# A change to a kernel

A Trainium2 kernel in raw Bass. Each change is traced through the code before it is run; then its result is given, and at the end why.

## The inputs

From the reference program:

~~~python
kernel_name = 'mk_xattn_ffn_d4_seqx_r8_81bec6'
~~~

The reference program's inputs, by name, type and shape:

~~~text
x: float32 [32, 128, 128]
ctx_1024: float32 [32, 128, 128]
fside_Bx16_0: float32 [32, 16]
mask_BxS2_if0: int32 [32, 128]
L0_xattn_w_q: float32 [128, 128]
L0_xattn_b_q: float32 [128]
L0_xattn_w_k: float32 [128, 128]
L0_xattn_b_k: float32 [128]
L0_xattn_w_v: float32 [128, 128]
L0_xattn_b_v: float32 [128]
L0_xattn_w_out: float32 [128, 128]
L0_xattn_b_out: float32 [128]
L0_ffn_w_freq_real: float32 [128, 128]
L0_ffn_w_freq_imag: float32 [128, 128]
L0_ffn_bias: float32 [128]
L1_xattn_Wk: float32 [128, 128]
L1_xattn_bk: float32 [128]
L1_xattn_Wv: float32 [128, 128]
L1_xattn_bv: float32 [128]
L1_xattn_Wq: float32 [128, 128]
L1_xattn_bq: float32 [128]
L1_xattn_Woff: float32 [80, 128]
L1_xattn_boff: float32 [80]
L1_xattn_Wo: float32 [128, 128]
L1_xattn_bo: float32 [128]
L1_ffn_gate_w: float32 [8, 128]
L1_ffn_w_up: float32 [8, 384, 128]
L1_ffn_w_down: float32 [8, 128, 192]
L1_ffn_sg_gate: float32 [192, 128]
L1_ffn_sg_up: float32 [192, 128]
L1_ffn_sg_down: float32 [128, 192]
L2_xattn_ln1_w: float32 [128]
L2_xattn_ln1_b: float32 [128]
L2_xattn_ln2_w: float32 [128]
L2_xattn_ln2_b: float32 [128]
L2_xattn_Wq: float32 [128, 1024]
L2_xattn_Wkv: float32 [128, 2048]
L2_xattn_Wout: float32 [1024, 128]
L2_ffn_router_w: float32 [128, 8]
L2_ffn_router_b: float32 [8]
L2_ffn_w1: float32 [8, 128, 1024]
L2_ffn_w2: float32 [8, 512, 128]
L3_xattn_Wq: float32 [128, 128]
L3_xattn_bq: float32 [128]
L3_xattn_Wk: float32 [128, 128]
L3_xattn_bk: float32 [128]
L3_ffn_gate_w: float32 [64, 128]
L3_ffn_gate_bias: float32 [64]
L3_ffn_Wg: float32 [64, 88, 128]
L3_ffn_Wu: float32 [64, 88, 128]
L3_ffn_Wd: float32 [64, 128, 88]
L3_ffn_Sg: float32 [176, 128]
L3_ffn_Su: float32 [176, 128]
L3_ffn_Sd: float32 [128, 176]
~~~

## The kernel

This version passes the check below. Parts that the changes do not touch are left out, as marked.

~~~python
from contextlib import ExitStack
import numpy as np
import concourse.bass as bass
from concourse import mybir
F32 = mybir.dt.float32
BF16 = mybir.dt.bfloat16
I32 = mybir.dt.int32
U16 = mybir.dt.uint16
U32 = mybir.dt.uint32
ALU = mybir.AluOpType
ACT = mybir.ActivationFunctionType
X = mybir.AxisListType.X
ds = bass.ds
P = 128
B = 32
GB = 4
G = B // GB
GT = GB * P
# ... lines 19 to 21 left out
H = 16
# ... lines 23 to 26 left out
    def __init__(self, sem, per, earlier=0):
        self.sem, self.per, self.credit = sem, per, per + 1 + earlier
    def at(self, g, n):
        return g * self.per + (self.credit + n)
# ... lines 31 to 39 left out
def run_sequences(eng, step, chain=None, links=0):
    c = lambda g: (Chain(eng, chain, g, links),) if chain else ()
    with eng.Fori(0, G - 1) as g:
        cs = c(g)
        for b in range(1, GB + 1):
            step(g, b, *cs)
    cs = c(G - 1)
    for b in range(1, GB):
        step(G - 1, b, *cs)
def more(g, b):
    return not isinstance(g, int) or g * GB + b < B
# ... lines 51 to 62 left out
    def take(self, n, dt=F32):
        words = n if dt == F32 else (n + 1) // 2
        assert self.used + words <= self.words, (self.used, words, self.words)
        at = self.words - self.used - words if self.from_end else self.used
        v = self.tensor[:, at:at + words]
        self.used += words
        return v if dt == F32 else v.bitcast(dt)
# ... lines 70 to 73 left out
        self.psum = ctx.enter_context(nc.psum_tensor("psum", [P, 8 * 512], F32))
        self.bank = [self.psum[:, i * 512:(i + 1) * 512] for i in range(8)]
# ... lines 76 to 89 left out
    def shared_counter(self, name, per, loops, credit=CREDIT):
        if name not in self.shared_sems:
            self.shared_sems[name] = [self.sem(name), 0]
            if credit:
                self.credits.append(Counter(self.shared_sems[name][0], credit - 1))
        entry = self.shared_sems[name]
        c = Counter(entry[0], per)
        c.credit = credit + entry[1]
        entry[1] += per * loops
        return c
def take_stats(core, b):
    return core.nc.vector.bn_stats(core.ln_stat[:, ds(b * 6, 6)], core.x[:, ds(b * P, P)]).then_inc(core.ln_sems[0], 1)
def layernorm(core, src, start, dst_t, t_scale=None, t_bias=None, taken=False, twice=False, buffers=None):
# ... lines 103 to 113 left out
    st = stat.rearrange("p (b s) -> p b s", s=6)
# ... lines 115 to 124 left out
    def dve_moments(v):
        v.wait_ge(stats_done, (n + 1) * B)
        nc.vector.tensor_tensor(mean, st[:, :, 1], st[:, :, 4], ALU.add).then_inc(chain, 1)
        nc.vector.tensor_tensor(delta, st[:, :, 1], st[:, :, 4], ALU.subtract).then_inc(chain, 1)
        nc.vector.tensor_tensor(dev, st[:, :, 2], st[:, :, 5], ALU.add).then_inc(chain, 1)
# ... lines 130 to 164 left out
    def act(a):
        with a.Fori(0, G) as g:
            for half in range(2):
                a.wait_ge(turned.sem, turned.at(g, half + 1))
                out = dst_t[:, ds(g * GT + half * 2 * P, 2 * P)]
                if t_scale is None:
                    ins = nc.scalar.activation(out, core.bank[half][:, 0:2 * P], ACT.Copy)
                else:
                    ins = nc.scalar.activation(out, core.bank[half][:, 0:2 * P], ACT.Identity,
                                               bias=t_bias, scale=t_scale)
                ins.then_inc(copied.sem, 1)
    return dict(dve=dve, dve_stats=dve_stats, dve_moments=dve_moments, dve_normalise=dve_normalise,
                pool=pool, pe=pe, act=act), (copied.sem, copied.at(G, 0))
def stage_attention0(core, arena, start):
    nc, d, bank = core.nc, core.dram, core.bank
    DH, QUADS = P // H, H // GB
    SCALE = 1.0 / DH ** 0.5
    xnT, ctxT, x = core.xnT, core.ctxT, core.x
# ... lines 183 to 189 stand in the diff
    vm = arena.take(GB * H * 40)
    ones = arena.take(P)
    nm = arena.take(2 * H)
    nm2 = [arena.take(P, BF16) for _ in range(2)]
    nmT = [arena.take(P, BF16) for _ in range(2)]
    pT = [arena.take(GT) for _ in range(2 * QUADS)]
    rsum = arena.take(P)
    aoT = arena.take(P)
    w_in = core.sem("a0_w_in")
# ... lines 199 to 205 stand in the diff
    mx = core.shared_counter("att_mx", GB * QUADS, G)
    nms = core.shared_counter("att_nms", GB, G)
    nmt = core.shared_counter("att_nmt", GB, G)
    nmc = core.shared_counter("att_nmc", GB, G)
    st = core.shared_counter("att_st", GB * QUADS, G)
    ex = core.shared_counter("att_ex", GB * QUADS, G)
    av = core.shared_counter("att_av", GB, G)
    aon = core.shared_counter("att_aon", GB, G)
# ... lines 214 to 216 left out
    def load(s):
        s.dma_start(w, d["a0_w"]).then_inc(w_in, 16)
        s.dma_start(bqk, d["a0_bqk"]).then_inc(w_in, 16)
        s.dma_start(core.bias_all, d["bias_rows"]).then_inc(w_in, 16)
        s.dma_start(core.bf16_all.bitcast(U16), d["consts_bf16"]).then_inc(w_in, 16)
        s.dma_start(ctxT[:, :], d["ctxT"]).then_inc(w_in, 16)
    def pool(p):
        nc.gpsimd.memset(vm, 0.0).then_inc(ones_set, 1)
        nc.gpsimd.memset(ones, 0.0).then_inc(ones_set, 1)
        p.wait_ge(ones_set, 2)
        for r in range(4):
# ... lines 228 to 246 stand in the diff
    def dve(v):
# ... lines 248 to 253 stand in the diff
            for t in range(QUADS):
                nc.vector.tensor_reduce(n[:, t * 4:t * 4 + 4], bank[t][:, :].rearrange("p (h k) -> p h k", h=4),
                                        X, ALU.max, negate=True).then_inc(mx.sem, 1)
        def split_max(g, b, c):
            n = nm[:, b % 2 * H:b % 2 * H + H]
            v.wait_ge(nmt.sem, nmt.at(g, b - 1))
            v.wait_ge(mx.sem, mx.at(g, (b + 1) * QUADS))
            parts = nm2[b % 2].rearrange("p (j s h) -> p j s h", s=2, h=H)
            every = n.unsqueeze(1).to_broadcast([P, 4, H])
            c.link(nc.vector.tensor_copy(parts[:, :, 0, :], every))
            nc.vector.tensor_tensor(parts[:, :, 1, :], every, parts[:, :, 0, :], ALU.subtract).then_inc(nms.sem, 1)
# ... lines 265 to 267 left out
            v.wait_ge(yd.sem, yd.at(g, b))
            nc.vector.tensor_tensor(aoT, bank[6][:, 0:P], rsum, ALU.mult).then_inc(aon.sem, 1)
        def update(g, b):
            v.wait_ge(yd.sem, yd.at(g, b + 1))
            xs = x[:, ds((g * GB + b) * P, P)]
            nc.vector.tensor_tensor(xs, xs, bank[6][:, 2 * P:3 * P], ALU.add).then_inc(xd.sem, 1)
        def stats(g, b):
            v.wait_ge(xd.sem, xd.at(g, b + 1))
            take_stats(core, g * GB + b)
# ... lines 277 to 289 stand in the diff
        step(0, 0, c)
        run_sequences(v, step, chain, c.n)
        normalise(G - 1, GB - 1, Chain(v, chain, G - 1, chain.per - 1))
        update(G - 1, GB - 1)
        stats(G - 1, GB - 1)
    def pe(t):
        fns["pe"](t)
        t.wait_ge(w_in, 80)
        t.wait_ge(ln_sem, ln_n)
        def rows(j):
# ... lines 300 to 306 stand in the diff
                    ins = nc.tensor.matmul(bank[j][:, r * P:(r + 1) * P], qm[b % GB][rows(j), r * P:(r + 1) * P],
                                           kT[rows(j), b % GB * P:(b % GB + 1) * P], start=True, stop=True)
                    if r == 3:
                        ins.then_inc(nat.sem, 1)
        def turn_max(g, b):
# ... lines 312 to 318 stand in the diff
            quads = (2 * pair, 2 * pair + 1)
            for q in quads:
                nc.tensor.matmul(bank[4 + q % 2], kT[rows(q), b % GB * P:(b % GB + 1) * P], qm[b % GB][rows(q), :],
                                 start=True, stop=False)
            for r in range(4):
                for q in quads:
                    h = q * 4 + r
                    ins = nc.tensor.matmul(bank[4 + q % 2][:, r * P:(r + 1) * P],
                                           core.sel_head[rows(q), h * P:(h + 1) * P], nmT[b % 2][rows(q), :],
                                           start=False, stop=r == 3)
                    if r == 3:
                        ins.then_inc(st.sem, 1)
        def weigh(g, b):
            t.wait_ge(ex.sem, ex.at(g, (b + 1) * QUADS))
            t.wait_ge(ones_set, 6)
            t.wait_ge(aon.sem, aon.at(g, b))
            t.wait_ge(xd.sem, xd.at(g, b))
            for part in range(2):
                for r in range(4):
                    for q in range(QUADS):
                        weights = ones[:, r * 32:(r + 1) * 32] if part else \
                            vm[:, (b % GB * QUADS + q) * 160 + r * 32:(b % GB * QUADS + q) * 160 + (r + 1) * 32]
                        ins = nc.tensor.matmul(bank[6][rows(q), part * P:(part + 1) * P], weights,
                                               pT[b % 2 * QUADS + q][:, r * P:(r + 1) * P], start=r == 0, stop=r == 3)
            ins.then_inc(av.sem, 1)
        def project_out(g, b):
            t.wait_ge(aon.sem, aon.at(g, b + 1))
            nc.tensor.matmul(bank[6][:, 2 * P:3 * P], aoT, wo, start=True, stop=False)
            nc.tensor.matmul(bank[6][:, 2 * P:3 * P], core.ones_row, core.bias["a0_out"], start=False, stop=True) \
# ... lines 348 to 354 stand in the diff
            t.wait_ge(ct.sem, ct.at(g, b + 1))
            nc.tensor.matmul(bank[7][:, 3 * P:4 * P], cT[:, b % GB * P:(b % GB + 1) * P], wv, start=True, stop=False)
# ... lines 357 to 383 stand in the diff
        a.wait_ge(ones_set, 6)
        def copy_max(g, b):
            a.wait_ge(nmt.sem, nmt.at(g, b + 1))
            a.wait_ge(st.sem, st.at(g, (b - 1) * QUADS))
            nc.scalar.activation(nmT[b % 2], bank[7][:, 0:P // 2].bitcast(BF16), ACT.Copy).then_inc(nmc.sem, 1)
        def exps(g, b, pair):
            a.wait_ge(st.sem, st.at(g, b * QUADS + 2 * pair + 2))
            for q in (2 * pair, 2 * pair + 1):
                a.wait_ge(av.sem, av.at(g, b - 1))
                nc.scalar.activation(pT[b % 2 * QUADS + q], bank[4 + q % 2], ACT.Exp, scale=SCALE).then_inc(ex.sem, 1)
        def copy_qkv(g, b):
# ... lines 395 to 403 stand in the diff
            nc.scalar.activation(out, bank[7][:, 3 * P:4 * P].rearrange("p (h e) -> p h e", h=H), ACT.Copy).then_inc(qkv.sem, 1)
        def step(g, b):
            exps(g, b, 0)
            copy_qkv(g, b + 2)
            exps(g, b, 1)
            if more(g, b + 1):
                copy_max(g, b + 1)
        copy_qkv(0, 0)
# ... lines 412 to 414 left out
        run_sequences(a, step)
    return dict(load=load, pool=pool, dve=dve, pe=pe, act=act), [(xd.sem, xd.at(G, 0))]
def stage_fourier_ffn(core, arena, start):
    nc, d, bank = core.nc, core.dram, core.bank
# ... lines 419 to 423 left out
    xT = arena.take(GT)
    fns, ln_done = layernorm(core, x, start, dst_t=xnT, taken=True)
    w_in = core.sem("f0_w_in")
# ... lines 427 to 432 left out
    def pool(p):
        fns["pool"](p)
        p.wait_ge(*ln_done)
        with p.Fori(0, G) as g:
            for half in range(2):
                p.wait_ge(yd.sem, yd.at(g, half - 1))
                nc.gpsimd.tensor_copy(xT[:, half * 2 * P:(half + 1) * 2 * P],
                                      xnT[:, ds(g * GT + half * 2 * P, 2 * P)]).then_inc(ct.sem, 1)
    def pe(t):
# ... lines 442 to 451 left out
        with t.Fori(0, G) as g:
            for half in range(2):
                t.wait_ge(ct.sem, ct.at(g, half + 1))
                t.wait_ge(xd.sem, xd.at(g, half - 1))
                for b in range(2):
                    out = bank[2 + half][:, b * P:(b + 1) * P]
                    nc.tensor.matmul(out, xT[:, (half * 2 + b) * P:(half * 2 + b + 1) * P], m, start=True, stop=False)
                    ins = nc.tensor.matmul(out, core.ones_row, core.bias["ffn0"], start=False, stop=True)
# ... lines 460 to 466 left out
    def dve(v):
        fns["dve"](v)
        with v.Fori(0, G) as g:
            for half in range(2):
                v.wait_ge(yd.sem, yd.at(g, half + 1))
                xs = x[:, ds(g * GT + half * 2 * P, 2 * P)]
# ... lines 473 to 477 left out
def run_lagged(step, eng, chain=None, links=0):
    c = lambda g: (Chain(eng, chain, g, links),) if chain else ()
    with eng.Fori(0, G - 2) as g:
        cs = c(g)
        for b in range(2, GB + 2):
            step(g, b, *cs)
        assert not chain or cs[0].n == links + chain.per, (cs[0].n, links, chain.per)
    cs = c(G - 2)
    for b in range(2, 2 * GB + 2):
        step(G - 2, b, *cs)
def stage_attention1(core, arena, start):
    nc, d, bank = core.nc, core.dram, core.bank
    x, xnT, ctxT = core.x, core.xnT, core.ctxT
    NK, DH = 5, P // H
# ... lines 492 to 504 left out
    qpT, qn = arena.take(GT), arena.take(GT)
    cT = arena.take(GT)
# ... lines 507 to 510 left out
    kvs = [arena.take(3 * GT, BF16) for _ in range(2)]
# ... lines 512 to 521 left out
    w_in, set_, pre = core.sem("a1_w_in"), core.sem("a1_set"), core.sem("a1_pre")
# ... lines 523 to 569 left out
    def pool(p):
        for sem, n in start:
# ... lines 572 to 583 left out
        def split_kv(g, b):
            p.wait_ge(kvd.sem, kvd.at(g, b + 1))
            k4 = parts(b)
            nc.gpsimd.tensor_tensor(k4[:, 1, 0], kvr, ones[:, 0:1].to_broadcast([P, 2 * P]), ALU.mult).then_inc(kvl.sem, 1)
            p.wait_ge(kvl.sem, kvl.at(g, 2 * b + 1))
            nc.gpsimd.tensor_tensor(k4[:, 2, 0], kvr, k4[:, 1, 0], ALU.subtract).then_inc(kvl.sem, 1)
        def step(g, b):
            if more(g, b + 2):
                turn_in(g, b + 2)
            if more(g, b + 1):
                split_kv(g, b + 1)
# ... lines 595 to 599 left out
        run_lagged(step, p)
# ... lines 601 to 607 left out
    def pe(t):
# ... lines 609 to 615 left out
        def project_q(g, b):
            nc.tensor.matmul(bank[6], wq, xnT[:, ds((g * GB + b) * P, GT)], start=True, stop=True).then_inc(qpj.sem, 1)
        def offsets(g, b):
            t.wait_ge(qpc.sem, qpc.at(g, b // GB + 1))
            for i in range(GB):
                out = bank[6][:, i * R:(i + 1) * R]
                nc.tensor.matmul(out, qpT[:, i * P:(i + 1) * P], woff, start=True, stop=False)
                ins = nc.tensor.matmul(out, core.ones_row, core.bias["a1_off"], start=False, stop=True)
# ... lines 624 to 629 left out
        def project_kv(g, b):
# ... lines 631 to 633 left out
            nc.tensor.matmul(out, core.ones_row, core.bias["a1_kv"], start=False, stop=True).then_inc(kvp.sem, 1)
# ... lines 635 to 671 left out
        def project_out(g, b):
            t.wait_ge(cxc.sem, cxc.at(g, b + 1))
            nc.tensor.matmul(bank[7][:, P:2 * P], cxT, wo, start=True, stop=False)
            nc.tensor.matmul(bank[7][:, P:2 * P], core.ones_row, core.bias["a1_out"], start=False, stop=True) \
                .then_inc(yd.sem, 1)
        def step(g, b):
            if not more(g, b):
                t.wait_ge(xd.sem, xd.at(g, b - 2))
                turn_ctx(g, b - 2)
                project_out(g, b - 2)
                return
            for m in range(OCTS):
                n = b * OCTS + m
                if more(g, (n + 2) // OCTS):
                    places(g, n + 2)
                sample(g, n)
                if m == 1 and more(g, b + 1):
                    t.wait_ge(offr.sem, offr.at(g, (b + 2) // GB + 1) if more(g, b + 2) else offr.at(G, 0))
                    t.wait_ge(qnc.sem, qnc.at(g, (b + 1) // 2 + 1))
                    project_kv(g, b + 1)
                if m == 1 and b >= 2:
                    turn_ctx(g, b - 2)
                if m == 3 and b >= 2:
                    project_out(g, b - 2)
                if m == 4 and b % GB == 1 and more(g, b + 3):
                    t.wait_ge(kvd.sem, kvd.at(g, b + 2))
                    project_q(g, b + 3)
                if m == 4 and b % 2 == 0 and more(g, b + 2):
                    t.wait_ge(kvd.sem, kvd.at(g, b + 2))
                    turn_q(g, b + 2)
                if m == 5 and more(g, b + 1):
                    t.wait_ge(xd.sem, xd.at(g, b - 1))
                    turn_rows(g, b + 1)
                if m == 6 and b % GB == 1 and more(g, b + 3):
                    offsets(g, b + 3)
# ... lines 707 to 717 left out
        run_lagged(step, t)
    def act(a):
# ... lines 720 to 722 left out
        def copy_q(g, b):
            a.wait_ge(qpj.sem, qpj.at(g, b // GB + 1))
            nc.scalar.activation(qpT, bank[6], ACT.Identity, bias=bq).then_inc(qpc.sem, 1)
# ... lines 726 to 756 left out
        def step(g, b):
            if not more(g, b):
                if more(g, b - 1):
                    copy_values(g, b - 1, NK - 1)
                    exps(g, b - 1)
                copy_ctx(g, b - 2)
                return
            for m in range(OCTS):
                if m not in DVE_OCTS:
                    onehot(g, b * OCTS + m)
                if m == 1 and b:
                    copy_values(g, b - 1, NK - 1)
                if m == 3 and b >= 2:
                    copy_ctx(g, b - 2)
                if m == 3 and b:
                    exps(g, b - 1)
                if m in (3, 5, 7, 9):
                    copy_values(g, b, (m - 3) // 2)
                if m == 4 and more(g, b + 1):
                    high_part(g, b + 1)
                if m == 6 and b % GB == 1 and more(g, b + 3):
                    copy_q(g, b + 3)
                if m == 6 and b % 2 == 0 and more(g, b + 2):
                    copy_qn(g, b + 2)
                if m == 7 and more(g, b + 1):
                    copy_rows(g, b + 1)
# ... lines 783 to 788 left out
        run_lagged(step, a)
    def dve(v):
# ... lines 791 to 804 left out
        def spread(row, g, b):
            return row[:, ds(g * GB + b, GB)].unsqueeze(2).to_broadcast([P, GB, R])
        def wrap_turns(g, b, c):
            v.wait_ge(off.sem, off.at(g, b // GB + 1))
            nc.vector.tensor_tensor(v3(t_), v3(bank[6][:, 0:GB * R]),
                                    ref.unsqueeze(1).to_broadcast([P, GB, R]), ALU.add).then_inc(offr.sem, 1)
            v.wait_ge(offr.sem, offr.at(g, b // GB + 1))
            c.link(nc.vector.tensor_tensor(t_, t_, token.to_broadcast([P, GB * R]), ALU.add))
# ... lines 813 to 849 left out
        def key_products(g, b, k):
# ... lines 851 to 856 left out
            nc.vector.tensor_tensor(prod[:, k * 2 * P:(k + 1) * 2 * P].rearrange("p (i h e) -> p i h e", i=2, h=H), g4,
                                    q4.unsqueeze(1).to_broadcast([P, 2, H, DH]), ALU.mult).then_inc(kp.sem, 1)
        def scores(g, b, ch):
# ... lines 860 to 867 left out
            nc.vector.tensor_tensor(s3, s3, mxs.unsqueeze(1).to_broadcast([P, NK, H]), ALU.subtract) \
                .then_inc(scd.sem, 1)
        def weights(g, b, ch):
# ... lines 871 to 873 left out
            ch.link(nc.vector.scalar_tensor_tensor(by_head(pw), by_head(ee), 0.5,
                                                   sm.unsqueeze(1).to_broadcast([P, NK, H]), ALU.mult, ALU.mult))
            at = b % GB * 2 * R
            nc.vector.tensor_tensor(aw.rearrange("p (k i h) -> p k i h", i=2, h=H),
                                    w01[:, at:at + 2 * R].rearrange("p (k i h) -> p k i h", i=2, h=H),
                                    by_head(pw).unsqueeze(2).to_broadcast([P, NK, 2, H]), ALU.mult) \
                .then_inc(awd.sem, 1)
        def weigh_values(g, b):
            v.wait_ge(awd.sem, awd.at(g, b + 1))
            v.wait_ge(gc.sem, gc.at(g, (b + 1) * NK))
            nc.vector.tensor_tensor(pv.rearrange("p (r e) -> p r e", e=DH),
                                    gv[b % 2].rearrange("p (r e) -> p r e", e=DH),
                                    aw.unsqueeze(2).to_broadcast([P, 2 * R, DH]), ALU.mult).then_inc(vpd.sem, 1)
# ... lines 887 to 895 left out
        def step(g, b, c):
            if b and more(g, b - 1):
                key_products(g, b - 1, NK - 1)
                scores(g, b - 1, c)
            if not more(g, b):
                if more(g, b - 1):
                    weights(g, b - 1, c)
                    weigh_values(g, b - 1)
                update(g, b - 2)
                if more(g, b - 1):
                    sum_values(g, b - 1)
                return
            key_products(g, b, 0)
            if more(g, b + 1):
                rest_part(g, b + 1)
            if b:
                weights(g, b - 1, c)
            for m in DVE_OCTS[0:1]:
                onehot(g, b * OCTS + m)
            if b >= 2:
                update(g, b - 2)
            if b % GB == 3 and more(g, b + 1):
                place_rows(g, b + 1, c)
            key_products(g, b, 1)
            if b:
                weigh_values(g, b - 1)
            if b % GB == 2 and more(g, b + 2):
                wrap_rest(g, b + 2, c)
            key_products(g, b, 2)
            if b:
                sum_values(g, b - 1)
            for m in DVE_OCTS[1:2]:
                onehot(g, b * OCTS + m)
            if b % GB == 2 and more(g, b + 2):
                wrap_last(g, b + 2, c)
            key_products(g, b, 3)
            if b % GB == 0:
                cell_weights(g, b, c)
            if b % GB == 1 and more(g, b + 3):
                wrap_turns(g, b + 3, c)
            if b % GB == 2 and more(g, b + 2):
                cells(g, b + 2, c)
# ... lines 938 to 946 left out
        run_lagged(step, v, chain, c.n)
    return dict(load=load, sp=sp, pool=pool, dve=dve, pe=pe, act=act), [(xd.sem, xd.at(G, 0))]
def stage_attention2(core, arena, start):
    nc, d, bank = core.nc, core.dram, core.bank
    x, xnT = core.x, core.xnT
    DH = 64
    TILES = H * DH // P
# ... lines 954 to 959 left out
    qT = arena.take(TILES * GT)
    kT = arena.take(TILES * GT)
    cT = arena.take(GT)
# ... lines 963 to 965 left out
    pT = [[arena.take(GT) for _ in range(2)] for _ in range(2)]
# ... lines 967 to 969 left out
    def columns(t, b):
        return slice(t * GT + b % GB * P, t * GT + (b % GB + 1) * P)
    def heads(b, half, part):
        at = b % 2 * H + half * 8 + part * 4
        return slice(at, at + 4)
    def probs_of(b, half, part):
        at = (half * 2 + part) * GT
        return probs[b % 2][:, at:at + GT]
    w_in, ctx_in, gain_set = (core.sem(f"a2_{n}") for n in ("w_in", "ctx_in", "gain_set"))
    ln_x, x_done = layernorm(core, x, start, dst_t=xnT, t_scale=lnp[:, 2:3], t_bias=lnp[:, 3:4], taken=True, twice=True)
    ln_ctx, ctx_done = layernorm(core, nat_buf, [(ctx_in, 16), (w_in, 48)] + start, dst_t=cnT,
                                 t_scale=lnp[:, 0:1], t_bias=lnp[:, 1:2],
                                 buffers=(qT[:, 0:6 * B], qT[:, 6 * B:10 * B], qT[:, 10 * B:11 * B]))
# ... lines 983 to 986 left out
    vc = core.shared_counter("att_qkv", 2 * GB, G)
# ... lines 988 to 1004 left out
    def pool(p):
# ... lines 1006 to 1011 left out
        def normalise(g, b, half):
            p.wait_ge(inv.sem, inv.at(g, 2 * b + half + 1))
            rows3 = probs[b % 2][:, half * 2 * GT:(half + 1) * 2 * GT].rearrange("p (h k) -> p h k", k=P)
            at = b % 2 * H + half * 8
            nc.gpsimd.tensor_tensor(rows3, rows3, share[:, at:at + 8].unsqueeze(2).to_broadcast([P, 8, P]),
                                    ALU.mult).then_inc(norm.sem, 1)
        def step(g, b):
            normalise(g, b, 1)
            if more(g, b + 2):
                turn_in(g, b + 2)
            if more(g, b + 1):
                normalise(g, b + 1, 0)
# ... lines 1024 to 1027 left out
        run_sequences(p, step)
    def dve(v):
# ... lines 1030 to 1039 left out
        def scale_q(g, b, half):
            v.wait_ge(pj.sem, pj.at(g, 4 * b + (Q1 if half else Q0) + 1))
            for i in range(4):
                t = half * 4 + i
                col = (g * GB + b) * TILES + t
                at = t * GT + b % GB * P
                ins = nc.vector.tensor_scalar(qT[:, at:at + P], proj_bank[0][:, i * P:(i + 1) * P], gain[:, ds(col, 1)],
# ... lines 1047 to 1067 left out
        def step(g, b):
            if more(g, b + 1):
                row_max(g, b + 1, 0)
            invert(g, b, 1)
            copy_turned(g, b, 0)
            if more(g, b + 2):
                scale_q(g, b + 2, 0)
            if b:
                update(g, b - 1)
            if more(g, b + 1):
                invert(g, b + 1, 0)
            copy_turned(g, b, 1)
            if more(g, b + 1):
                row_max(g, b + 1, 1)
            if more(g, b + 2):
                scale_q(g, b + 2, 1)
# ... lines 1084 to 1091 left out
        run_sequences(v, step)
        update(G - 1, GB - 1)
    def pe(t):
# ... lines 1095 to 1099 left out
        def natural(g, b, half):
# ... lines 1101 to 1103 left out
            for i in range(4):
                at = columns(half * 4 + i, b)
                for part in range(2):
                    ins = nc.tensor.matmul(nat_bank[part][:, i * P:(i + 1) * P], qT[rows(part), at], kT[rows(part), at],
# ... lines 1108 to 1132 left out
        def project_v(g, b, half, queries):
# ... lines 1134 to 1138 left out
            nc.tensor.matmul(proj_bank[half], cT[:, b % GB * P:(b % GB + 1) * P], wv[:, half * GT:(half + 1) * GT],
                             start=True, stop=True).then_inc(vp.sem, 1)
        def weigh(g, b, half):
            t.wait_ge(pc.sem, pc.at(g, 4 * b + 2 * half + 2))
            t.wait_ge(vc.sem, vc.at(g, 2 * b + 2))
            t.wait_ge(aon.sem, aon.at(g, 2 * b + half))
            for i in range(4):
                for part in range(2):
                    at = b % GB * H * DH + (2 * (half * 4 + i) + part) * DH
                    ins = nc.tensor.matmul(bank[4][rows(part), i * P:(i + 1) * P], v_rows[:, at:at + DH],
                                           pT[half][part][:, i * P:(i + 1) * P], start=True, stop=True)
            ins.then_inc(av.sem, 1)
        def project_out(g, b):
            t.wait_ge(aon.sem, aon.at(g, 2 * b + 2))
            t.wait_ge(xd.sem, xd.at(g, b))
            for k in range(TILES):
                ins = nc.tensor.matmul(bank[7][:, 0:P], aoT[:, k * P:(k + 1) * P], wo[:, k * P:(k + 1) * P],
                                       start=k == 0, stop=k == TILES - 1)
            ins.then_inc(yd.sem, 1)
        def step(g, b):
            if more(g, b + 1):
                natural(g, b + 1, 0)
            turn(g, b, 0)
            if b:
                project_out(g, b - 1)
            if more(g, b + 2):
                project(g, b + 2, Q0, b + 1)
                project(g, b + 2, K0, b + 1)
            weigh(g, b, 0)
            turn(g, b, 1)
            if more(g, b + 1):
                natural(g, b + 1, 1)
            if more(g, b + 2):
                project(g, b + 2, Q1, b + 1)
                project(g, b + 2, K1, b + 1)
            weigh(g, b, 1)
            if more(g, b + 1):
                for half in range(2):
                    project_v(g, b + 1, half, b + 3 if more(g, b + 2) else 0)
# ... lines 1178 to 1186 left out
        run_sequences(t, step)
        project_out(G - 1, GB - 1)
    def act(a):
# ... lines 1190 to 1192 left out
        def copy_k(g, b, half):
            a.wait_ge(pj.sem, pj.at(g, 4 * b + (K1 if half else K0) + 1))
            out = kT.rearrange("p (t b k) -> p t b k", b=GB, k=P)[:, half * 4:half * 4 + 4, b % GB, :]
            nc.scalar.activation(out, proj_bank[1].rearrange("p (t k) -> p t k", k=P), ACT.Copy).then_inc(kc.sem, 1)
        def copy_v(g, b, half):
            a.wait_ge(vp.sem, vp.at(g, 2 * b + half + 1))
            at = b % GB * H * DH + half * GT
            nc.scalar.activation(v_rows[:, at:at + GT], proj_bank[half], ACT.Copy).then_inc(vc.sem, 1)
        def exps(g, b, half):
            a.wait_ge(mx.sem, mx.at(g, 2 * b + half + 1))
            a.wait_ge(tp.sem, tp.at(g, 4 * (b - 2) + 2 * half + 2))
            for part in range(2):
                cols = heads(b, half, part)
                for i in range(4):
                    ins = nc.scalar.activation(probs_of(b, half, part)[:, i * P:(i + 1) * P],
                                               nat_bank[part][:, i * P:(i + 1) * P], ACT.Exp,
                                               bias=nm[:, cols.start + i:cols.start + i + 1],
                                               accum_out=total[:, cols.start + i:cols.start + i + 1])
            ins.then_inc(ex.sem, 1)
        def copy_out(g, b, half):
            a.wait_ge(av.sem, av.at(g, 2 * b + half + 1))
            a.wait_ge(yd.sem, yd.at(g, b))
            nc.scalar.activation(aoT[:, half * GT:(half + 1) * GT], bank[4], ACT.Copy).then_inc(aon.sem, 1)
        def step(g, b):
            if b:
                copy_out(g, b - 1, 1)
            if more(g, b + 1):
                exps(g, b + 1, 0)
            if more(g, b + 2):
                copy_k(g, b + 2, 0)
            copy_out(g, b, 0)
            if more(g, b + 1):
                exps(g, b + 1, 1)
            if more(g, b + 2):
                copy_k(g, b + 2, 1)
            if more(g, b + 1):
                copy_v(g, b + 1, 0)
                copy_v(g, b + 1, 1)
# ... lines 1231 to 1239 left out
        run_sequences(a, step)
        copy_out(G - 1, GB - 1, 1)
    return dict(load=load, pool=pool, dve=dve, pe=pe, act=act), [(xd.sem, xd.at(G, 0))]
def attention3(core, arena, start):
    nc, d, bank = core.nc, core.dram, core.bank
    x, xnT, ctxT = core.x, core.xnT, core.ctxT
    C1 = P + 1
    w, bqk = arena.take(2 * P), arena.take(2)
    ctxa = arena.take(B * C1)
    qT, kT, pT = arena.take(GT), arena.take(GT), arena.take(GT)
# ... lines 1250 to 1252 left out
    w_in, set_ = core.sem("a3_w_in"), core.sem("a3_set")
# ... lines 1254 to 1258 left out
    nmc = core.shared_counter("att_nmc", 1, G)
    st = core.shared_counter("att_st", 1, G)
# ... lines 1261 to 1264 left out
    def load(s):
        s.dma_start(w, d["a3_w"]).then_inc(w_in, 16)
        s.dma_start(bqk, d["a3_bqk"]).then_inc(w_in, 16)
# ... lines 1268 to 1270 left out
        for sem, n in start:
# ... lines 1272 to 1280 left out
    def pe_scores(t, g):
        t.wait_ge(pc.sem, pc.at(g, 0))
        nc.tensor.matmul(bank[0], w[:, 0:P], xnT[:, ds(g * GT, GT)], start=True, stop=True).then_inc(pj.sem, 1)
        nc.tensor.matmul(bank[1], w[:, P:2 * P], ctxT[:, ds(g * GT, GT)], start=True, stop=True) \
# ... lines 1285 to 1287 left out
        for b in range(GB):
            cols = slice(b * P, (b + 1) * P)
            ins = nc.tensor.matmul(bank[2][:, cols], qT[:, cols], kT[:, cols], start=True, stop=True)
        ins.then_inc(nat.sem, 1)
    def pe_values(t, g):
# ... lines 1293 to 1297 left out
        t.wait_ge(nmc.sem, nmc.at(g, 1))
        for b in range(GB):
            cols = slice(b * P, (b + 1) * P)
            nc.tensor.matmul(bank[4][:, cols], kT[:, cols], qT[:, cols], start=True, stop=False)
            ins = nc.tensor.matmul(bank[4][:, cols], core.sel_head[:, 0:P], nmT[:, cols], start=False, stop=True)
        ins.then_inc(st.sem, 1)
# ... lines 1304 to 1314 left out
    def act_scores(a, g):
        a.wait_ge(st.sem, st.at(g, 0))
        for i, dst in enumerate((qT, kT)):
            a.wait_ge(pj.sem, pj.at(g, i + 1))
            nc.scalar.activation(dst, bank[i], ACT.Identity, bias=bqk[:, i:i + 1]).then_inc(pc.sem, 1)
    def act_values(a, g):
        a.wait_ge(nmt.sem, nmt.at(g, 1))
        nc.scalar.activation(nmT, bank[3].bitcast(BF16)[:, 0:GT], ACT.Copy).then_inc(nmc.sem, 1)
        a.wait_ge(st.sem, st.at(g, 1))
# ... lines 1324 to 1349 left out
class Router:
    def __init__(self, core, arena, tag, experts, links, steps, group):
        self.group = group
        self.core, self.e, self.steps = core, experts, steps
# ... lines 1354 to 1367 left out
    def largest(self, c, sel, values, threshold, k, e):
        nc = self.core.nc
        v3 = lambda a: a[:, 0:self.group * e].rearrange("p (b e) -> p b e", e=e)
        thr = threshold.unsqueeze(2).to_broadcast([P, self.group, e])
# ... lines 1372 to 1378 left out
        c.link(nc.vector.tensor_tensor(v3(self.cum), v3(self.cum), left.unsqueeze(2).to_broadcast([P, self.group, e]),
# ... lines 1380 to 1382 left out
class Top2Softmax(Router):
# ... lines 1384 to 1386 left out
    def dve(self, v, g, psum):
# ... lines 1388 to 1400 left out
        bc = lambda a: a.unsqueeze(2).to_broadcast([P, self.group, 8])
# ... lines 1402 to 1413 left out
class Top1Softmax(Router):
# ... lines 1415 to 1417 left out
    def dve(self, v, g, psum):
# ... lines 1419 to 1421 left out
        bc = lambda a: a.unsqueeze(2).to_broadcast([P, self.group, 8])
# ... lines 1423 to 1439 left out
class GroupedTop8(Router):
    def __init__(self, core, arena, tag, group):
        super().__init__(core, arena, tag, 64, 24, 1, group)
        self.bias, self.reset8 = arena.take(64), arena.take(self.group * 8)
        self.groups = arena.take(self.group * 8 * 2)
        self.mask = self.eq
    def dve(self, v, g, psum):
# ... lines 1447 to 1452 left out
        c.link(nc.vector.tensor_tensor(v3(choice), v3(score), self.bias.unsqueeze(1).to_broadcast([P, self.group, 64]),
# ... lines 1454 to 1465 left out
        c.link(nc.vector.tensor_tensor(v8(masked), v8(choice), gsel.unsqueeze(2).to_broadcast([P, self.group * 8, 8]),
# ... lines 1467 to 1478 left out
        c.link(nc.vector.tensor_tensor(v3(sel), v3(sel), total.unsqueeze(2).to_broadcast([P, self.group, 64]), ALU.mult))
# ... lines 1480 to 1485 left out
def stage_experts(tag, make_router, experts, top_k, shared, width, rows, quads, router_bias=None, before=None, group=GB):
    TILES = -(-(B * P * top_k + experts * (P - 1)) // P)
    TILES = -(-TILES // (4 * quads)) * 4 * quads
    tiles = width // rows
    PER = 4 // tiles
    S = 4 // PER
# ... lines 1492 to 1501 left out
    def stage(core, arena, start):
        nc, d, bank = core.nc, core.dram, core.bank
# ... lines 1504 to 1521 left out
        scratch = arena.take(n_bufs * GT)
        bufs = [scratch[:, i * GT:(i + 1) * GT] for i in range(n_bufs)]
# ... lines 1524 to 1547 left out
        w_in, experts_in = core.sem(f"{tag}_w_in"), core.sem(f"{tag}_experts_in")
# ... lines 1549 to 1594 left out
        slots = [xnT[:, i * GT:(i + 1) * GT] for i in range(8)]
# ... lines 1596 to 1607 left out
        def load(s):
# ... lines 1609 to 1616 left out
            if own_scores:
                s.dma_start(router.bias, d[f"{tag}_bias"]).then_inc(w_in, 16)
# ... lines 1619 to 1708 left out
        def pe(t):
# ... lines 1710 to 1712 left out
            def shared_part(g, u):
                for k in range(2):
# ... lines 1715 to 1717 left out
                    nc.tensor.matmul(bank[u % 2 * 2 + k][0:rows, :], up[:, col:col + rows],
                                     xnT[:, ds(g * GT, GT)], start=True, stop=True).then_inc(ud.sem, 1)
# ... lines 1720 to 1730 left out
            def rank(g):
                t.wait_ge(rt.sem, rt.at(g, 1))
                nc.tensor.matmul(bank[7][:, 0:N], core.earlier_b, chosen, start=True, stop=False, skip_group_check=True)
                for b in range(group):
                    later = group - b
                    ins = nc.tensor.matmul(
                        bank[7][:, (b + 1) * experts:N + experts].rearrange("p (n e) -> p n e", e=experts), core.ones_b,
                        chosen[:, b * experts:(b + 1) * experts].unsqueeze(1).to_broadcast([P, later, experts]),
                        start=False, stop=b == group - 1, skip_group_check=True)
                ins.then_inc(rk.sem, 1)
            def score(g):
# ... lines 1742 to 1747 left out
                for b in range(group):
                    out = logits[:, b * experts:(b + 1) * experts]
                    ins = nc.tensor.matmul(out, xT[:, b * P:(b + 1) * P], gate_w, start=True, stop=router_bias is None)
                    if router_bias:
                        ins = nc.tensor.matmul(out, core.ones_row, core.bias[router_bias], start=False, stop=True)
# ... lines 1753 to 1833 left out
            def step(g, u, first=False, last=False):
                if not (last and u == UNITS - 1):
                    up_products(g, u + 1)
                if u % S == 0 and not (last and u // S + AHEAD >= quads):
                    turn_x(g, u // S + AHEAD)
                turn_hidden(g, u)
                if not first:
                    down_products(g, u - 1)
# ... lines 1842 to 1848 left out
        def act(a):
# ... lines 1850 to 1862 left out
            def stage_rows(g, first_of_all=False):
                for i in range(2):
# ... lines 1865 to 1867 left out
                    nc.scalar.activation(
                        staged[i].rearrange("p (b k d) -> p b k d", b=HALF, k=top_k)[:, :, :, 0:P],
                        xn[:, i * HALF * P:(i + 1) * HALF * P].rearrange("p (b d) -> p b d", d=P).unsqueeze(2)
                        .to_broadcast([P, HALF, top_k, P]), ACT.Copy).then_inc(xl[i].sem, 1)
# ... lines 1872 to 1910 left out
            def step(g, u, first=False, last=False):
                if not (last and u == UNITS - 1):
                    silu(g, u + 1)
                if u % S == 0 and not (last and u // S + AHEAD >= quads):
                    copy_x(g, u // S + AHEAD)
                if not first and u % S == 0:
                    weigh_y(g, u // S - 1)
# ... lines 1918 to 1933 left out
        def dve(v):
# ... lines 1935 to 1940 left out
            st = stat.rearrange("p (b s) -> p b s", s=6)
            def spread(g):
# ... lines 1943 to 1950 left out
                nc.vector.tensor_tensor(mean, st[:, :, 1], st[:, :, 4], ALU.add)
                nc.vector.tensor_tensor(delta, st[:, :, 1], st[:, :, 4], ALU.subtract)
                c.link(nc.vector.tensor_tensor(dev, st[:, :, 2], st[:, :, 5], ALU.add))
# ... lines 1954 to 1973 left out
            def add_shared(g, e):
                v.wait_ge(yd.sem, yd.at(g, e + 1))
                v.wait_ge(xd.sem, xd.at(g, e))
                xs_ = x[:, ds(g * GT, GT)]
# ... lines 1978 to 1982 left out
            def rank(g):
                c = Chain(v, ranks, g)
                v.wait_ge(rk.sem, rk.at(g, 1))
                c.link(nc.vector.tensor_tensor(be(key), be(bank[7][:, 0:N]),
                                               carry.unsqueeze(1).to_broadcast([P, group, experts]), ALU.add))
# ... lines 1988 to 1996 left out
                for b in range(group):
                    ins = nc.vector.tensor_tensor(
                        found4[:, b], key[:, b * experts:(b + 1) * experts].unsqueeze(1).to_broadcast(pairs[:1] + pairs[2:]),
                        best3[:, b, :].unsqueeze(2).to_broadcast(pairs[:1] + pairs[2:]), ALU.is_equal)
                c.link(ins)
                for b in range(group):
                    ins = nc.vector.tensor_tensor(
                        found4[:, b], found4[:, b],
                        router.comb[:, b * experts:(b + 1) * experts].unsqueeze(1).to_broadcast(pairs[:1] + pairs[2:]),
# ... lines 2006 to 2046 left out
            over_cols = lambda a_: a_.unsqueeze(1).to_broadcast(shape)
            ended, here = (router.scratch[:, i * COLS * experts:(i + 1) * COLS * experts]
                           .rearrange("p (c e) -> p c e", e=experts) for i in range(2))
            ids = tile_id[:, 0:COLS].unsqueeze(2).to_broadcast(shape)
# ... lines 2051 to 2086 left out
            def step(g, u, first=False, last=False):
                v.wait_ge(ht.sem, ht.at(g, u + 1))
                v.wait_ge(dn.sem, dn.at(g, u - 1))
                nc.vector.tensor_copy(hTs[u % 2][0:rows], bank[6 + u % 2][0:rows, :]).then_inc(hc.sem, 1)
                if not (last and u == UNITS - 1):
                    hidden(g, u + 1)
                if u % S == S - 1 and not (last and u // S + AHEAD >= quads):
                    tags(g, u // S + AHEAD)
# ... lines 2095 to 2119 left out
BIAS_ROWS = {"a0_v": P, "a0_out": P, "ffn0": P, "a1_kv": 2 * P, "a1_off": 80, "a1_out": P, "router2": 8}
CONSTS = {"ident": P, "ones_row": P, "ones_row_cut": P, "head_mask": H, "neg_half": B,
          "dft_cos": P, "dft_sin": P, "dft_msin": P}
def build(nc, d, out, last_stage):
    with ExitStack() as ctx:
        core = Core(nc, ctx, d)
        core.x = core.sb("x", B * P)
        core.ctxT = core.sb("ctxT", B * P)
        core.xnT = core.sb("xnT", B * P)
        core.ln_stat, core.ln_moments = core.sb("ln_stat", 6 * B)[:, :], core.sb("ln_moments", 4 * B)[:, :]
        core.ln_rstd, core.ln_xn = core.sb("ln_rstd", B)[:, :], core.sb("ln_xn", GT)
        consts = core.sb("consts", sum(CONSTS.values()))
        at = 0
# ... lines 2133 to 2135 left out
        core.held = core.sem("held")
        core.ident, core.ones_row = core.const["ident"], core.const["ones_row"]
        core.head_mask, core.neg_half = core.const["head_mask"], core.const["neg_half"]
        bias = core.sb("bias_rows", sum(BIAS_ROWS.values()))
        core.bias, at = {}, 0
        for name, n in BIAS_ROWS.items():
            core.bias[name] = bias[:, at:at + n]
            at += n
        cb = core.sb("consts_bf16", 3 * P + H * P, BF16)
        core.bias_all, core.bf16_all = bias[:, :], cb[:, :]
        core.ident_b, core.sel_head = cb[:, 0:P], cb[:, P:P + H * P]
        core.earlier_b, core.ones_b = cb[:, P + H * P:2 * P + H * P], cb[:, 2 * P + H * P:3 * P + H * P]
# ... lines 2148 to 2158 left out
        def _(s):
# ... lines 2160 to 2164 left out
            for i, st in enumerate(stages):
# ... lines 2166 to 2169 left out
                if "sp" in st:
                    st["sp"](s)
# ... lines 2172 to 2176 left out
        def _(t):
            for st in stages:
                st["pe"](t)
        @block.scalar
        def _(a):
            for st in stages:
                st["act"](a)
        @block.vector
        def _(v):
            for st in stages:
                st["dve"](v)
        @block.gpsimd
        def _(p):
            for st in stages:
                st["pool"](p)
# ... lines 2192 to 2210 left out
    earlier = (k[:, None] < k[None, :]).astype(np.float32)
# ... lines 2212 to 2297 left out
~~~

## The check

Each version is built for the chip and then run in the instruction-level simulator with its race detector on. The run must end, and the outputs must be finite and agree with the reference within bounds. A version can fail by a data race, a semaphore race, a deadlock, NaN or inf, wrong values, a read of memory that it has not written, or a refusal by the build. The simulator fills memory that was never written with NaN and refuses most reads of bytes that still belong to an earlier tile.

## Change 1, to the kernel above

~~~diff
--- before.py
+++ after.py
@@ -183,7 +183,7 @@
     w = arena.take(4 * P)
     wq, wk, wv, wo = (w[:, i * P:(i + 1) * P] for i in range(4))
     bqk = arena.take(2)
-    qT, kT = arena.take(GT), arena.take(GT)
+    kT = arena.take(GT)
     qm = [arena.take(GT) for _ in range(GB)]
     row_mask = arena.take(4)
     cT = arena.take(GB * P)
@@ -199,7 +199,7 @@
     ones_set, masks_set = core.sem("a0_ones_set"), core.sem("a0_masks_set")
     fns, (ln_sem, ln_n) = layernorm(core, x, start, dst_t=xnT)
     proj = core.shared_counter("att_proj", GB, G)
-    qkv = core.shared_counter("att_qkv", 3 * GB, G)
+    qkv = core.shared_counter("att_qkv", 2 * GB, G)
     ct = core.shared_counter("att_ct", GB, G)
     qm_p = core.shared_counter("att_qm_p", GB, G)
     nat = core.shared_counter("att_nat", GB * QUADS, G)
@@ -228,19 +228,12 @@
             nc.gpsimd.memset(ones[:, r * 40:r * 40 + DH], 1.0).then_inc(ones_set, 1)
         fns["pool"](p)
         p.wait_ge(w_in, 80)
-        p.wait_ge(masks_set, 1)
         def prepare(g, b):
             if not more(g, b):
                 return
             p.wait_ge(proj.sem, proj.at(g, b - GB + 1))
             nc.gpsimd.tensor_copy(cT[:, b % GB * P:(b % GB + 1) * P], ctxT[:, ds((g * GB + b) * P, P)]) \
                 .then_inc(ct.sem, 1)
-            p.wait_ge(qkv.sem, qkv.at(g, 3 * b + 1))
-            p.wait_ge(st.sem, st.at(g, (b - GB + 1) * QUADS))
-            nc.gpsimd.tensor_tensor(
-                qm[b % GB].rearrange("p (r q) -> p r q", r=4),
-                qT[:, b % GB * P:(b % GB + 1) * P].unsqueeze(1).to_broadcast([P, 4, P]),
-                row_mask.unsqueeze(2).to_broadcast([P, 4, P]), ALU.mult).then_inc(qm_p.sem, 1)
         with p.Fori(0, G) as g:
             for b in range(GB):
                 prepare(g, b)
@@ -248,6 +241,12 @@
         fns["dve"](v)
         nc.vector.tensor_reduce(row_mask, core.head_mask.rearrange("p (j r) -> p r j", r=4), X, ALU.add) \
             .then_inc(masks_set, 1)
+        def mask_queries(g, b):
+            v.wait_ge(qkv.sem, qkv.at(g, 2 * b + 2))
+            v.wait_ge(st.sem, st.at(g, (b - GB + 1) * QUADS))
+            nc.vector.scalar_tensor_tensor(
+                qm[b % GB].rearrange("p (r q) -> p r q", r=4), bank[7][:, P:2 * P].unsqueeze(1).to_broadcast([P, 4, P]),
+                bqk[:, 0:1], row_mask.unsqueeze(2).to_broadcast([P, 4, P]), ALU.add, ALU.mult).then_inc(qm_p.sem, 1)
         def row_max(g, b):
             n = nm[:, b % 2 * H:b % 2 * H + H]
             v.wait_ge(nat.sem, nat.at(g, (b + 1) * QUADS))
@@ -277,13 +276,18 @@
         def step(g, b, c):
             if more(g, b + 1):
                 row_max(g, b + 1)
+            if more(g, b + 1):
+                split_max(g, b + 1, c)
+            if more(g, b + 2):
+                mask_queries(g, b + 2)
             if b:
                 normalise(g, b - 1, c)
-            if more(g, b + 1):
-                split_max(g, b + 1, c)
-            if b:
                 update(g, b - 1)
                 stats(g, b - 1)
+        v.wait_ge(w_in, 80)
+        v.wait_ge(masks_set, 1)
+        mask_queries(0, 0)
+        mask_queries(0, 1)
         c = Chain(v, chain, 0)
         row_max(0, 0)
         split_max(0, 0, c)
@@ -300,7 +304,7 @@
             return slice(j * 32, (j + 1) * 32)
         def natural(g, b):
             t.wait_ge(qm_p.sem, qm_p.at(g, b + 1))
-            t.wait_ge(qkv.sem, qkv.at(g, 3 * b + 3))
+            t.wait_ge(qkv.sem, qkv.at(g, 2 * b + 2))
             t.wait_ge(mx.sem, mx.at(g, b * QUADS))
             for r in range(4):
                 for j in range(QUADS):
@@ -312,7 +316,8 @@
             t.wait_ge(nms.sem, nms.at(g, b + 1))
             t.wait_ge(nmc.sem, nmc.at(g, b))
             if more(g, b + 1):
-                t.wait_ge(qkv.sem, qkv.at(g, 3 * (b + 2)))
+                t.wait_ge(qkv.sem, qkv.at(g, 2 * (b + 2)))
+                t.wait_ge(qm_p.sem, qm_p.at(g, b + 2))
             nc.tensor.transpose(bank[7][:, 0:P // 2].bitcast(BF16), nm2[b % 2], core.ident_b).then_inc(nmt.sem, 1)
         def turned_scores(g, b, pair):
             t.wait_ge(ex.sem, ex.at(g, b * QUADS + pair * 2))
@@ -348,7 +353,8 @@
                 .then_inc(yd.sem, 1)
         def project(g, b):
             t.wait_ge(nmc.sem, nmc.at(g, b - 1))
-            t.wait_ge(qkv.sem, qkv.at(g, 3 * b))
+            t.wait_ge(qkv.sem, qkv.at(g, 2 * b))
+            t.wait_ge(qm_p.sem, qm_p.at(g, b))
             at = ds((g * GB + b) * P, P)
             nc.tensor.matmul(bank[7][:, P:2 * P], wq, xnT[:, at], start=True, stop=True)
             nc.tensor.matmul(bank[7][:, 2 * P:3 * P], wk, ctxT[:, at], start=True, stop=True)
@@ -357,27 +363,28 @@
             nc.tensor.matmul(bank[7][:, 3 * P:4 * P], core.ones_row, core.bias["a0_v"], start=False, stop=True) \
                 .then_inc(proj.sem, 1)
         def step(g, b):
-            t.wait_ge(nmc.sem, nmc.at(g, b + 1))
-            turned_scores(g, b, 0)
+            if more(g, b):
+                t.wait_ge(nmc.sem, nmc.at(g, b + 1))
+                turned_scores(g, b, 0)
+            if b >= 2:
+                project_out(g, b - 2)
             if more(g, b + 1):
                 natural(g, b + 1)
-            if b:
-                weigh(g, b - 1)
             if more(g, b + 2):
                 project(g, b + 2)
-            turned_scores(g, b, 1)
+            if more(g, b):
+                turned_scores(g, b, 1)
+            if b and more(g, b - 1):
+                weigh(g, b - 1)
             if more(g, b + 1):
                 turn_max(g, b + 1)
-            if b:
-                project_out(g, b - 1)
         project(0, 0)
         project(0, 1)
         natural(0, 0)
         turn_max(0, 0)
         step(0, 0)
-        run_sequences(t, step)
-        weigh(G - 1, GB - 1)
-        project_out(G - 1, GB - 1)
+        step(0, 1)
+        run_lagged(step, t)
     def act(a):
         fns["act"](a)
         a.wait_ge(w_in, 80)
@@ -395,9 +402,8 @@
             if not more(g, b):
                 return
             a.wait_ge(proj.sem, proj.at(g, b + 1))
-            a.wait_ge(qm_p.sem, qm_p.at(g, b - GB + 1))
+            a.wait_ge(st.sem, st.at(g, (b - GB + 1) * QUADS))
             slot = slice(b % GB * P, (b % GB + 1) * P)
-            nc.scalar.activation(qT[:, slot], bank[7][:, P:2 * P], ACT.Identity, bias=bqk[:, 0:1]).then_inc(qkv.sem, 1)
             nc.scalar.activation(kT[:, slot], bank[7][:, 2 * P:3 * P], ACT.Identity, bias=bqk[:, 1:2]) \
                 .then_inc(qkv.sem, 1)
             out = vm[:, b % GB * H * 40:(b % GB + 1) * H * 40].rearrange("p (h n) -> p h n", n=40)[:, :, 0:DH]
~~~

### Trace

1. Hunks in order.
   - `qT` leaves the arena. `kT`, `qm` and everything after them move down by GT words.
   - `att_qkv` goes from 3·GB to 2·GB per loop.
   - Pool loses the masking op and its waits on `masks_set`, `qkv` and `st`.
   - DVE gains `mask_queries`: it reads bank 7 columns P:2P, `bqk` and `row_mask`, writes `qm`, and increments `qm_p`.
   - The DVE `step` is reordered, with new prologue waits and two prologue masks.
   - The PE waits in `natural`, `turn_max` and `project` are rescaled, and `qm_p` waits are added.
   - The PE `step` is reordered: `project_out` lags by two, `weigh` moves later, and `run_lagged` drives it.
   - ACT loses the q copy and gets a `st` wait in place of the `qm_p` wait.

2. Does anything printed still use `qT` in attention0? `natural` and `turned_scores` use `qm[b % GB]` and `kT`. Only Pool and `copy_qkv` used `qT`, and both uses are gone. The arena shrinks, so space is no question.

3. Counter totals. `copy_qkv(b)` now increments `qkv` twice, on kT and on vm, so 32 sequences give 64 = 2·GB·G. `shared_counter` adds `per * loops` = 64 to the next user's credit, so stage_attention2's `vc` starts correctly. `qm_p` still gets one increment per sequence, now all from DVE. Pool no longer increments it.

4. Is the new instruction legal? `scalar_tensor_tensor(out, bank[7]..., bqk[:, 0:1], row_mask..., ALU.add, ALU.mult)` has one tensor input in PSUM and one in SBUF. The Trainium skill's PSUM page allows at most one tensor input from PSUM on VectorE and does not count pointer scalars. Shapes are [P,4,P] on all three. All operands start at partition 0, so no quadrant mismatch arises. The value is (q + bq)·mask, as before. `bqk` is covered by `v.wait_ge(w_in, 80)`, and `row_mask` by `v.wait_ge(masks_set, 1)` after the reduce that increments it.

5. Bank 7 has three engines on it, so can two meet? Take PE step b=4.
   - `project(6)` waits `nmc.at(5)` (copy_max(4) done), `qkv.at(12)` (ACT copies of 5 done) and `qm_p.at(6)` (mask 5 done). PE is then alone.
   - `copy_qkv(6)` waits `proj.at(7)`.
   - `mask_queries(6)` waits `qkv.at(14)`, which is both ACT copies of 6, so DVE follows ACT.
   - `turn_max(5)` waits `qkv.at(14)` and `qm_p.at(7)`, so the transpose follows the DVE read.
   - `copy_max(5)` waits `nmt.at(6)`.
   
   The five accesses form a strict sequence. At the start, `project(0,1)` waits `qkv.at(2)` and `qm_p.at(1)`, and `turn_max(0,0)` waits `qkv.at(4)` and `qm_p.at(2)`. At the end, `turn_max(31)` skips those waits, but `turn_max(30)` already waited for 64 and 32. No bank 7 conflict.

6. Bank 6 with the lagged output. In step b PE issues `project_out(b-2)`, which waits `aon.at(b-1)`: normalise(b-2) has finished its read of bank 6. `weigh(b-1)` comes later and waits `xd.at(b-1)`: update(b-2) has read columns 2P:3P. `normalise(b-1)` writes `aoT` after `yd.at(b-1)`, when project_out(b-2) has read the old one. The next `project_out(b-1)` waits for aon of b-1. PE and DVE alternate on the bank. The accumulation pair of `project_out` is still issued back to back, so no bits are cleared in its open group.

7. Slot reuse.
   - `mask_queries(6)` overwrites `qm[2]`, last read for sequence 2. It waits `st.at(12)`, so turned_scores(2) is done, and natural(2) preceded it on PE, whose matmuls complete in order.
   - `copy_qkv(6)` overwrites the kT slot of 2 behind the same `st.at(12)`.
   - The vm slot of 2 is read by `weigh(2)`, which now runs later, and `copy_qkv` has no av wait of its own. Is it exposed? ACT step 4 calls `exps(4, 0)` first, which executes `a.wait_ge(av.sem, av.at(g, b - 1))` = av.at(3), so weigh(0..2) are complete. `copy_qkv(6)` comes after that wait on the same queue, which closes it.
   - pT: `exps(5)` waits av.at(4), so weigh(3) is done.
   - nmT: `copy_max(5)` waits `st.at(16)`, so turned_scores(3) is done.
   - nm2: `split_max(5)` waits `nmt.at(4)`, so transpose 3 is done.
   - cT: Pool waits `proj.at(b-3)`, and project is its only reader.

8. Can the reordering deadlock? First trips:
   - PE `project(0,0)`, then ACT copies 0, then DVE mask 0, then PE `project(0,1)`.
   - ACT copy 1 stands in left-out lines 412–414. The printed ACT loop starts from b+2, so those lines must hold it. Then DVE mask 1.
   - `natural(0,0)`, row_max, split_max, `turn_max(0,0)`, copy_max, `step(0,0)`.
   
   Middle trip, with DVE in step b-1:
   - `update(b-2)` blocks on `yd.at(b-1)`, that is, on PE step b's `project_out(b-2)`.
   - Before it PE needs nmc.at(b+1) and turned_scores(b,0). nmc comes from `turn_max(b)`, which needs split_max(b) and mask_queries(b+1), and both precede normalise and update in DVE step b-1.
   - turned_scores(b,0) needs ex.at(4b), that is exps(b-1,1), which needs only av.at(b-2) and st of b-1.
   - DVE then takes row_max(b+1), which needs `natural(b+1)`, issued after that project_out.
   - `weigh(b-1)` needs xd.at(b-1), which that same project_out released.
   - DVE's `mask_queries(b+2)` needs `project(b+2)`, which waits only for mask b+1, done one DVE step earlier.
   
   Every edge points backwards. No cycle.

9. Loop coverage on PE. `step(0,0)` and `step(0,1)` come first. `Fori(0, 6)` runs b=2..5, sequences 2 to 25. The static tail, g=6 and b=2..9, covers 26 to 33. At b=8, `more(6,8)` is 32<32, false, so only `project_out(6)` and `weigh(7)` run, and `more(6,7)` holds. At b=9 only `project_out(7)` runs. Each function is hit for each of the 32 sequences. The largest loop index is 5·4+7 = 27, in range. With per = k·GB, at(g, k·(b+4)) equals at(g+1, k·b). `run_lagged`'s assertion is skipped because `chain` is None.

10. The DVE chain. Swapping split_max and normalise keeps each step's link total. If normalise has one link (its first lines are left out), the prologue makes 2, each full step 2, and the tail reaches 7 before `Chain(..., chain.per - 1)`, as before. `mask_queries` links nothing.

11. Pool now finishes earlier, since only `proj` paces it. Its next work is the following stage's layernorm part, whose waits are left out. The Pool op it used to trail wrote only `qm`. No printed line depends on that pacing.

12. Weighing. The riskiest new access is DVE's read of bank 7 beside ACT and PE. It is closed by `v.wait_ge(qkv.sem, qkv.at(g, 2 * b + 2))` on one side and by `qm_p.at(g, b + 2)` in `turn_max` and `qm_p.at(g, b)` in `project` on the other. The later `weigh` against the vm rewrite is closed by the av wait in `exps`. The remaining doubt is in left-out lines, so the forecast is a pass.

Verdict before the run: it passes the check (chance of passing: 88 in 100).

### Result

The version passed the check.

## Why change 1 passed

A near version failed with a data race:

~~~text
PsumBankConflict: PSUM bank conflict (core 0): DVE READ(psum) and the earlier Activation READ(psum) both use PSUM bank 7, partitions 0-31, and nothing orders them: the earlier instruction is Activation instruction #17 and engine DVE is only synchronized with Activation instructions through #16.
Prior Instruction I-16471 : ACT Activation wait:S[att_st]>=117 out=[dt.float32@scratch_set+514:[[35840, 128], [1, 128]]] in=[dt.float32@psum_set+3840:[[4096, 128], [1, 128]], dt.float32@scratch_set+513:[[35840, 128], [1, 1]], 1, 0] func=ActivationFunctionType.Identity  update:S[att_qkv]++1
[cut]
~~~

From that version to this one:

~~~diff
--- before.py
+++ after.py
@@ -243,5 +243,5 @@
             .then_inc(masks_set, 1)
         def mask_queries(g, b):
-            v.wait_ge(proj.sem, proj.at(g, b + 1))
+            v.wait_ge(qkv.sem, qkv.at(g, 2 * b + 2))
             v.wait_ge(st.sem, st.at(g, (b - GB + 1) * QUADS))
             nc.vector.scalar_tensor_tensor(
@@ -364,6 +364,7 @@
                 .then_inc(proj.sem, 1)
         def step(g, b):
-            t.wait_ge(nmc.sem, nmc.at(g, b + 1))
-            turned_scores(g, b, 0)
+            if more(g, b):
+                t.wait_ge(nmc.sem, nmc.at(g, b + 1))
+                turned_scores(g, b, 0)
             if b >= 2:
                 project_out(g, b - 2)
@@ -372,6 +373,7 @@
             if more(g, b + 2):
                 project(g, b + 2)
-            turned_scores(g, b, 1)
-            if b:
+            if more(g, b):
+                turned_scores(g, b, 1)
+            if b and more(g, b - 1):
                 weigh(g, b - 1)
             if more(g, b + 1):
@@ -384,7 +386,4 @@
         step(0, 1)
         run_lagged(step, t)
-        project_out(G - 1, GB - 2)
-        weigh(G - 1, GB - 1)
-        project_out(G - 1, GB - 1)
     def act(a):
         fns["act"](a)
~~~

The change moves the query masking from Pool, which read `qT` in SBUF, to DVE, which reads `bank[7][:, P:2 * P]`. ACT still copies k and v out of columns 2P:3P and 3P:4P of that bank. The columns differ, but the PSUM skill page makes bank × quadrant the unit: two engines there at once collide, and two reads count.

In this version `v.wait_ge(qkv.sem, qkv.at(g, 2 * b + 2))` holds DVE until both ACT copies of sequence b have completed. The near version had `v.wait_ge(proj.sem, proj.at(g, b + 1))`, the same event that frees ACT. Its message names a DVE read and the ACT Identity from `psum_set+3840`. Bank 7 starts at 3584, so this is column 2P, the k copy into `kT`. DVE was synchronized only through ACT #16, not #17.

On the other side, PE cannot write the bank under DVE's read: `turn_max` waits `qm_p.at(g, b + 2)` and `project` waits `qm_p.at(g, b)`. For b=4 the order is project(6), two ACT copies, mask(6), transpose(5), copy_max(5). The kernel before the change had only ACT reading these projections, so it had no such pair.

On a chip. No chip run of this version is shown, and a pass in the simulator leaves that open.

The trace in hindsight. The forecast was right. Step 5 decided it: it named the `qkv` wait that puts DVE after both ACT copies, the line the near version lacked. Step 8 has one false clause: `project(b+2)` "waits only for mask b+1". Its printed waits are also `nmc.at(g, b + 1)`, `qkv.at(g, 2 * b + 4)` and `ct.at(g, b + 3)`, with b the index of the step that calls it. All of them come from work issued earlier, so the no-cycle finding stands. Step 8 on copy 1, step 10 on normalise's link and step 11 on Pool's next stage rested on left-out lines; the pass shows no fault there in the simulator.

To carry over. When an operation moves to another engine and now reads a PSUM bank and quadrant that a second engine also reads, check that one of the two engines is held until the other's reads have completed, and that they do not both wait merely for the matmul, even if the columns differ.
